# A change to a kernel

A Trainium2 kernel in raw Bass. Each change is traced through the code before it is run; then its result is given, and at the end why.

## The inputs

From the reference program:

~~~python
kernel_name = 'mk_cond_seq_d2_seqx_r2_78c132'
~~~

The reference program's inputs, by name, type and shape:

~~~text
x: float32 [4, 1024, 512]
cond_1024: float32 [4, 512]
L0_cond_ada_w: float32 [512, 3072]
L0_cond_ada_b: float32 [3072]
L0_cond_ssm_w1: float32 [512, 512]
L0_cond_ssm_b1: float32 [512]
L0_cond_ssm_w2: float32 [512, 512]
L0_cond_ssm_b2: float32 [512]
L0_cond_ff_w1: float32 [512, 1024]
L0_cond_ff_b1: float32 [1024]
L0_cond_ff_w2: float32 [1024, 512]
L0_cond_ff_b2: float32 [512]
L1_cond_ln_g: float32 [512]
L1_cond_ln_b: float32 [512]
L1_cond_Wg: float32 [512, 512]
L1_cond_bg: float32 [512]
L1_cond_Wb: float32 [512, 512]
L1_cond_bb: float32 [512]
L1_cond_Wqkv: float32 [1536, 512]
L1_cond_bqkv: float32 [1536]
L1_cond_Wp: float32 [512, 512]
L1_cond_bp: float32 [512]
L1_cond_W1: float32 [2048, 512]
L1_cond_b1: float32 [2048]
L1_cond_W2: float32 [512, 2048]
L1_cond_b2: float32 [512]
~~~

## The kernel

This version passes the check below. Parts that the changes do not touch are left out, as marked.

~~~python
from contextlib import ExitStack
from itertools import islice
import concourse.bass as bass
from concourse import mybir
P = 128
B, N, D = 4, 1024, 512
T = B * N
FF = 2 * D
H, HD = 16, 32
KT = D // P
FT = FF // P
CH = 512
NCH = T // CH
TT = CH // P
# ... lines 15 to 18 left out
RING = 3
# ... lines 20 to 24 left out
L0_EPS, L1_EPS = 1e-6, 1e-5
F32 = mybir.dt.float32
F32R = mybir.dt.float32r
ALU = mybir.AluOpType
# ... lines 29 to 38 stand in the diff
HI, LO = 0, 1
TERMS = ((HI, HI), (HI, LO), (LO, HI))
class Shared:
    pass
def add_bias(pe, sh, out):
    pe.matmul(out, sh.ones2[:], sh.bias_rows[:], start=True, stop=False)
def split_product(pe, out, stationary, moving, start, stop):
    for n, (a, b) in enumerate(TERMS):
        last = pe.matmul(out, stationary(a), moving(b), start=start and n == 0, stop=stop and n == len(TERMS) - 1)
    return last
def wait_apart(eng, passed, waits):
    for semaphore, value in waits:
        eng.wait_ge(semaphore, value)
    eng.sem_inc(passed, 1)
def early(nc, *specs):
    with ExitStack() as ctx:
        return [ctx.enter_context(nc.sbuf_tensor(*spec)) for spec in specs]
def load_stack_keys(eng, sh, ks, g, slot):
    for row, part in enumerate((HI, LO, HI)):
        src = sh.qk_d[1, part, g].rearrange("(j d) n -> d j n", d=HD)
        eng.dma_start(ks[HD * row:HD * (row + 1), slot].bitcast(F32), src).then_inc(sh.stack_loaded[slot], 16)
def load_stack_queries(eng, sh, qs, g, slot, half):
    for row, part in enumerate((HI, HI, LO)):
        src = sh.qk_d[0, part, g, :, half * CH:(half + 1) * CH].rearrange("(j d) n -> d j n", d=HD)
# ... lines 63 to 73 left out
def load_style(eng, sh, b):
    for i in range(2):
        eng.dma_start(sh.style[:, b % 2, i], sh.rows_d[2 + i, b].partition_broadcast(P)).then_inc(sh.st_loaded[b % 2], 16)
def project_chunk(pe, sh, s):
    a = sh.projection_a[s % A_RING]
    pe.wait_ge(sh.a_loaded[s % A_RING], 16 * KT * (s // A_RING + 1))
    for t in range(TT):
# ... lines 81 to 84 left out
        for k in range(KT):
            ins = split_product(pe, acc[:], lambda part: a[:, k, part, t * P:(t + 1) * P], lambda part: sh.wp[:, part, k, :], False, k == KT - 1)
        ins.then_inc(sh.p_done, 1)
def first_max(n):
    unit, keys = divmod(n, 2)
    half, u = divmod(unit, UNITS)
    return half, u, keys
def split_in_place(eng, sh, n):
# ... lines 93 to 110 stand in the diff
        stats = sb("su_stats", [P, TT, 6])
        mv = sb("su_mv", [P, TT, 2])
        ve = sb("su_ve", [P, TT])
        rstd = sb("su_rstd", [P, TT])
# ... lines 115 to 228 stand in the diff
            nc.gpsimd.memset(sh.eps[:, 0], L0_EPS)
            nc.gpsimd.memset(sh.eps[:, 1], L1_EPS).then_inc(ve_ready, 1)
            pool.wait_ge(mv_ready, TT)
# ... lines 232 to 250 stand in the diff
        def sem(name):
            return ctx.enter_context(nc.semaphore(name))
        x = sh.xa
        x1 = sb("l0_x1", [P, 2, TT, D])
# ... lines 255 to 278 stand in the diff
        f2_done = sem("l0_f2_done")
        gated = [sem("l0_l2_gated"), sem("l0_f2_gated")]
        x1_ready = sem("l0_x1_ready")
        x2_ready = sem("l0_x2_ready")
# ... lines 283 to 288 left out
        stats_ready = [sem("l0_stats1_ready"), sem("l0_stats2_ready")]
        mv_ready = [sem("l0_mv1_ready"), sem("l0_mv2_ready")]
        ve_ready = [sem("l0_ve1_ready"), sem("l0_ve2_ready")]
        rstd_ready = [sem("l0_rstd1_ready"), sem("l0_rstd2_ready")]
        ps = sh.ps
# ... lines 294 to 300 left out
        U_L1, U_T2, U_T1, U_F1 = 0, 4, 8, 12
        def uses(s, at):
            return at - U_T1 if s is None else KT + PER * s + at
        def before(s):
            return None if isinstance(s, int) and s == 0 else s - 1
        def banks(parity, flip):
            lo = 4 * ((parity + flip) % 2)
            return ps[lo:lo + 4]
        block = ctx.enter_context(nc.Block())
        @block.sync
        def _(sp):
            def load_x(s):
                sp.dma_start(x[:], x_v[s]).then_inc(x_loaded, 16)
            def load_gate(which, b):
                sp.dma_start(gate[:, which, :], sh.rows_d[1 - which, b].partition_broadcast(P)).then_inc(gate_loaded[which], 16)
                sp.dma_start(gated_bias[:, which, :], sh.rows_d[SPREAD.index((BIAS_MSA, BIAS_MLP)[which]), b].partition_broadcast(P)).then_inc(bias_loaded[which], 16)
            def step(s, parity, b_next, first, last):
# ... lines 318 to 322 left out
                if not first:
                    store(s - 1, 1 - parity)
                    if parity == 0 and not last:
                        load_gate(1, b_next)
            def store(s, slot):
                if isinstance(s, int) and s == NCH - 1:
                    for t in range(TT):
                        sp.wait_ge(x2_ready, TT * s + t + 1)
                        sp.dma_start(x2_v[s][:, t], x1[:, slot, t]).then_inc(x1_free, 16)
                    return
                sp.wait_ge(x2_ready, TT * (s + 1))
                sp.dma_start(x2_v[s], x1[:, slot]).then_inc(x1_free, 16)
# ... lines 335 to 345 stand in the diff
            step(NCH - 1, 1, None, False, True)
            sp.wait_ge(x1_ready, TT * NCH)
            sp.wait_ge(x1_free, 16 * NCH)
            sp.dma_start(x[:], x2_v[0]).then_inc(first_x2_loaded, 16)
            load_qkv(0)
            load_qkv(1)
            sp.wait_ge(f1_done, FT * NCH)
# ... lines 353 to 358 stand in the diff
            def turn(which, s, half):
                for t in range(TT):
                    if which == 1:
                        pe.wait_ge(xn_ready[which], TT * s + t + 1)
                    elif not (isinstance(s, int) and s == 0):
                        pe.wait_ge(xn_ready[which], TT * (s - 1) + t + 1)
                    for k in range(KT):
                        last = pe.transpose(half[k][:, t * P:(t + 1) * P], xn[which][:, t, k * P:(k + 1) * P], sh.ident[:])
                    last.then_inc(turned[which], 1)
# ... lines 368 to 373 left out
            def to_tokens(w, src, n_in, half, ready_from, done, between=None):
                def add(t, k):
                    return split_product(pe, half[t][:], lambda a: src[:, a, k, t * P:(t + 1) * P],
                                         lambda a: w[a][:, k, :], k == 0, k == n_in - 1)
                for k in range(n_in):
                    if between is not None and k == n_in // 2:
                        between()
                    pe.wait_ge(gt_hi, ready_from + k + 1)
                    pe.wait_ge(gt_lo, ready_from + k + 1)
# ... lines 383 to 385 left out
                for t in range(TT):
                    add(t, n_in - 2)
                    add(t, n_in - 1).then_inc(done, 1)
            def second_ff(s, half, at=U_F1, between=None):
                pe.wait_ge(gt_full, uses(s, at) + TT)
                to_tokens(fw2, hf, FT, half, uses(s, at), f2_done, between)
            def step(s, parity, first, last):
                a, b = banks(parity, 0), banks(parity, 1)
                pe.wait_ge(gt_hi, uses(before(s), U_T1) + KT)
                pe.wait_ge(gt_lo, uses(before(s), U_T1) + KT)
                for m in range(KT):
                    if not first:
# ... lines 398 to 407 stand in the diff
                if first:
                    pe.wait_ge(ff1_lo, 2)
# ... lines 410 to 416 stand in the diff
                    pe.wait_ge(gt_lo, uses(s, U_T2) + k + 1)
                    for m in range(4):
                        ins = split_product(pe, b[m][:], lambda h: fw1[h][:, k, m * P:(m + 1) * P],
                                            lambda h: ht[:, h, k, :], k == 0, k == KT - 1)
                        if k == KT - 1:
                            ins.then_inc(f1_done, 1)
                if last:
                    pe.wait_ge(x2_ready, TT * s)
                for m in range(4):
# ... lines 426 to 432 stand in the diff
                step(2 * k + 1, 1, False, False)
                step(2 * k + 2, 0, False, False)
            step(NCH - 1, 1, False, True)
            second_ff(NCH - 1, banks(0, 0), U_F1 - KT)
        @block.scalar
        def _(act):
            def slot_free(u):
                return [] if isinstance(u, int) and u < 2 else [(gt_hi, u - 1), (gt_lo, u - 1)]
            def affine(which, s, prev, b, half):
                for k in range(KT):
                    wait_apart(act, sh.act_passed, [(turned[which], TT * (s + 1))] + slot_free(uses(*prev) + k))
                    nc.scalar.activation(gt[:, k % 2, :], half[k][:], ACT.Identity,
                                         bias=sh.mod[:, 2 * which + 1, k, bass.ds(b, 1)],
                                         scale=sh.mod[:, 2 * which, k, bass.ds(b, 1)]).then_inc(gt_full, 1)
            def gelu(func, done, s, at, ms, col, halves):
                for n, m in enumerate(ms):
                    act.wait_ge(done, len(ms) * s + n + 1)
                    for semaphore, value in slot_free(uses(s, at) + n):
                        act.wait_ge(semaphore, value)
                    nc.scalar.activation(gt[:, n % 2, :], halves[n][:], func,
                                         bias=sh.cols[:, col + m:col + m + 1]).then_inc(gt_full, 1)
            def step(s, parity, b, b_next, last):
                lo, hi = banks(parity, 0), banks(parity, 1)
                gelu(ACT.Gelu, l1_done, s, U_L1, range(KT), C_B1, lo)
                if isinstance(s, int) and s == 0:
                    for n in range(2, 6):
                        act.wait_ge(ff_loaded[n - 2], 16)
                        nc.scalar.copy(sh.w0[:, HI, n, :], sh.w0_raw[:, LO, n, :]).then_inc(ff_hi, 1)
                affine(1, s, (s, U_T2), b, hi)
# ... lines 462 to 468 stand in the diff
                step(2 * k + 2, 0, k + 1, k + 1, False)
            step(NCH - 1, 1, B - 1, None, True)
            act.wait_ge(f1_done, FT * NCH)
            for c in range(3):
                act.wait_ge(qkv_loaded[c], 16)
                nc.scalar.copy(sh.w0[:, HI, c, :], sh.w0_raw[:, LO, c, :]).then_inc(qkv_hi, 1)
        @block.vector
        def _(dve):
            def hi_parts(u0, n, dst):
                for i in range(n):
                    dve.wait_ge(gt_full, u0 + i + 1)
                    nc.vector.tensor_copy(dst[:, HI, i, :], gt[:, i % 2, :]).then_inc(gt_hi, 1)
            def ln_stats(which, s, src):
                s = s - (1 - which)
                for t in range(TT):
                    nc.vector.bn_stats(stats[:, which, t, :], src[:, t, :]).then_inc(stats_ready[which], 1)
                for t in range(TT):
                    wait_apart(dve, sh.dve_passed, [(stats_ready[which], TT * s + t + 1)])
# ... lines 487 to 495 left out
            def residual(which, s, half, src, dst, done, ready):
                for t in range(TT):
# ... lines 498 to 501 left out
                    nc.vector.tensor_tensor(dst[:, t, :], half[t][:], src[:, t, :], ALU.add).then_inc(ready, 1)
# ... lines 503 to 505 left out
            def step(s, parity, b, b_prev, first, last):
                lo, hi = banks(parity, 0), banks(parity, 1)
                hi_parts(uses(s, U_L1), KT, ht)
                if first:
                    for n in range(2, 4):
                        dve.wait_ge(ff_hi, n - 1)
                        split_in_place(nc.vector, sh, n).then_inc(ff1_lo, 1)
                dve.wait_ge(gate_loaded[0], 16 * (b + 1))
                dve.wait_ge(x1_free, 16 * (s + 1))
                residual(0, s, hi, x, x1[:, parity], l2_done, x1_ready)
                dve.wait_ge(x1_ready, TT * (s + 1))
                ln_stats(1, s, x1[:, parity])
                ln_apply(1, s, x1[:, parity])
                if not last:
# ... lines 520 to 525 stand in the diff
                if not first:
                    second_residual(s - 1, 1 - parity, lo, b_prev)
                if not last:
# ... lines 529 to 535 stand in the diff
                step(2 * k + 2, 0, k + 1, k, False, False)
            step(NCH - 1, 1, B - 1, B - 1, False, True)
            for c in range(3):
                dve.wait_ge(qkv_hi, c + 1)
                split_in_place(nc.vector, sh, c)
# ... lines 541 to 545 left out
        def _(pool):
            def lo_parts(u0, n, dst):
                for i in range(n):
                    pool.wait_ge(gt_hi, u0 + i + 1)
                    nc.gpsimd.tensor_tensor(dst[:, LO, i, :], gt[:, i % 2, :], dst[:, HI, i, :].bitcast(F32),
                                            ALU.subtract).then_inc(gt_lo, 1)
            def inv_std(which, s, eps=0):
                s = s - (1 - which)
                pool.wait_ge(mv_ready[which], TT * (s + 1))
                nc.gpsimd.tensor_tensor(ve[:, which, :], mv[:, which, :, 1], sh.eps[:, eps], ALU.add).then_inc(ve_ready[which], 1)
                pool.wait_ge(ve_ready[which], s + 1)
                nc.gpsimd.tensor_tensor(rstd[:, which, :], ve[:, which, :], sh.minus_half[:], ALU.pow).then_inc(rstd_ready[which], 1)
            def add_gated_bias(which, s, b, tokens):
                pool.wait_ge(bias_loaded[which], 16 * (b + 1))
                if which == 1:
                    pool.wait_ge(xn_ready[1], TT * (s + 1))
                elif not (isinstance(s, int) and s == 0):
                    pool.wait_ge(xn_ready[0], TT * s)
                for t in range(TT):
                    nc.gpsimd.tensor_tensor(tokens[:, t, :], tokens[:, t, :], gated_bias[:, which, :], ALU.add).then_inc(biased[which], 1)
# ... lines 566 to 571 stand in the diff
                add_gated_bias(0, s, b, x)
                if first:
                    split_ff2(4)
                else:
                    add_gated_bias(1, s - 1, b_prev, x1[:, 1 - parity])
                inv_std(1, s)
# ... lines 578 to 589 stand in the diff
                step(2 * k + 2, 0, k + 1, k, False)
            step(NCH - 1, 1, B - 1, B - 1, True)
            add_gated_bias(1, NCH - 1, B - 1, x1[:, 1])
            inv_std(0, NCH, eps=1)
def qkv_stage(nc, sh):
    with ExitStack() as ctx:
        def sb(name, shape, dt=F32):
            return ctx.enter_context(nc.sbuf_tensor(name, shape, dt))
        def sem(name):
            return ctx.enter_context(nc.semaphore(name))
# ... lines 600 to 603 left out
        nt = sb("qk_nt", [P, 2, 2, KT, CH], F32R)
        gt = sb("qk_gt", [P, KT, CH])
# ... lines 606 to 608 left out
        stats = sb("qk_stats", [P, TT, 6])
        mv = sb("qk_mv", [P, TT, 2])
        ve = sb("qk_ve", [P, TT])
        rstd = sb("qk_rstd", [P, TT])
        x_loaded = [sem("qk_x_loaded0"), sem("qk_x_loaded1")]
        stats_ready, mv_ready = sem("qk_stats_ready"), sem("qk_mv_ready")
        ve_ready, rstd_ready = sem("qk_ve_ready"), sem("qk_rstd_ready")
        xn_ready = sem("qk_xn_ready")
        turned = sem("qk_turned")
        gt_full, gt_hi, gt_lo = sem("qk_gt_full"), sem("qk_gt_hi"), sem("qk_gt_lo")
# ... lines 619 to 624 left out
        ps = sh.ps
# ... lines 626 to 654 left out
        def _(pe):
            def turn(s, lo=0):
                if lo is not None:
                    pe.wait_ge(qk_lo, lo)
                for t in range(TT):
                    pe.wait_ge(xn_ready, TT * s + t + 1)
                    for k in range(KT):
                        last = pe.transpose(ps[k][:, t * P:(t + 1) * P], xn[:, t, k * P:(k + 1) * P], sh.ident[:])
                    last.then_inc(turned, 1)
# ... lines 664 to 678 left out
            def step(s, parity, last):
                maxima = iter(range(FIRST_MAXIMA))
                first = isinstance(s, int) and s == 0
                if first:
                    pe.wait_ge(gt_full, KT)
                for k in range(KT if first else 0):
                    pe.wait_ge(gt_hi, k + 1)
                    pe.wait_ge(gt_lo, k + 1)
                    for m in range(KT):
                        ins = split_product(pe, ps[m][:], lambda a: w[:, a, 0, k, m * P:(m + 1) * P],
# ... lines 689 to 693 left out
                for m in range(KT if first else 0, NM):
                    if m >= KT and not (isinstance(s, int) and s == 0):
                        pe.wait_ge(v_ready, TT * (s - 1) + m - KT + 1)
                    for k in range(KT):
                        ins = split_product(pe, ps[m][:], lambda a: w[:, a, m // KT, k, (m % KT) * P:(m % KT + 1) * P],
# ... lines 699 to 777 left out
            def hi_parts(s, parity):
                for k in range(KT):
                    dve.wait_ge(gt_full, KT * s + k + 1)
                    nc.vector.tensor_copy(nt[:, parity, HI, k, :], gt[:, k, :]).then_inc(gt_hi, 1)
# ... lines 782 to 840 left out
            def lo_parts(s, parity):
                for k in range(KT):
                    pool.wait_ge(gt_hi, KT * s + k + 1)
                    nc.gpsimd.tensor_tensor(nt[:, parity, LO, k, :], gt[:, k, :],
                                            nt[:, parity, HI, k, :].bitcast(F32), ALU.subtract).then_inc(gt_lo, 1)
# ... lines 846 to 853 left out
def attention_stage(nc, sh, wp_t):
    with ExitStack() as ctx:
        def sb(name, shape, dt=F32):
            return ctx.enter_context(nc.sbuf_tensor(name, shape, dt))
        def sem(name):
            return ctx.enter_context(nc.semaphore(name))
        STEPS = QH * KC
        PAIRS = STEPS // 2
        SWITCH = PAIRS - LEAD
# ... lines 863 to 866 left out
        DC = CH // PARTS
        ROWS = P // HG
        DW = CH // ROWS
        x01, a23, a01, x23, sh.style = early(nc, *PROJECTION_TILES)
        sh.projection_a = [a01[:, 0], a01[:, 1], a23[:, 0], a23[:, 1]]
        sh.projection_x = [x01[:, 0], x01[:, 1], x23[:, 0], x23[:, 1]]
# ... lines 873 to 1241 left out
        def sb(name, shape, dt=F32):
            return ctx.enter_context(nc.sbuf_tensor(name, shape, dt))
        def sem(name):
            return ctx.enter_context(nc.semaphore(name))
# ... lines 1246 to 1249 left out
        stats = sb("o_stats", [P, TT, 6])
        mv = sb("o_mv", [P, 2, TT, 2])
        ve = sb("o_ve", [P, TT])
        rstd = sb("o_rstd", [P, 2, TT])
        x_loaded, st_loaded = sh.x_loaded, sh.st_loaded
        p_done, h1_ready = sh.p_done, sh.h1_ready
        stats_ready, mv_ready = sem("o_stats_ready"), sem("o_mv_ready")
        ve_ready, rstd_ready = sem("o_ve_ready"), sem("o_rstd_ready")
# ... lines 1258 to 1360 left out
def build(nc, x, cond_t, ada_w, wg_t, wb_t, row_bias, lngb, colpack, biasrows, neg_mask, ident, w1, w2, fw1, fw2, wqkv, wp_t, y,
          stages=5):
    with ExitStack() as ctx:
        sh = Shared()
        def sb(name, shape, dt=F32):
            return ctx.enter_context(nc.sbuf_tensor(name, shape, dt))
        sh.psum = ctx.enter_context(nc.psum_tensor("banks", [P, 8, CH], F32))
        sh.ps = [sh.psum[:, i] for i in range(8)]
        sh.ident = sb("ident_sb", [P, P])
        sh.cols = sb("cols", [P, NCOL])
        sh.mod = sb("mod", [P, len(TURNED), KT, B])
        sh.ones2 = sb("ones2", [P, P], F32R)
        sh.bias_rows = sb("bias_rows", [P, D], F32R)
        sh.minus_half = sb("minus_half", [P, TT])
        sh.eps = sb("eps", [P, 2, TT])
# ... lines 1376 to 1381 stand in the diff
        sh.x2_d = nc.dram_tensor("x2_scratch", [T, D], F32, kind="Internal").ap()
        sh.qk_d = nc.dram_tensor("qk_scratch", [2, 2, G, P, N], F32, kind="Internal").ap()
        sh.v_d = nc.dram_tensor("v_scratch", [G, P, KC, P], F32, kind="Internal").ap()
        sh.rden_d = nc.dram_tensor("rden_scratch", [QH, HG, CH], F32, kind="Internal").ap()
        sh.at_d = nc.dram_tensor("attn_scratch", [G, QH, P, 2, CH], F32, kind="Internal").ap()
        weights = [w1.rearrange("(k p) n -> p k n", p=P), w2.rearrange("(k p) n -> p k n", p=P)]
        weights += [fw1[256 * i:256 * (i + 1)].rearrange("(k p) n -> p k n", p=P) for i in range(2)]
        weights += [fw2[512 * i:512 * (i + 1)].rearrange("(k p) n -> p k n", p=P) for i in range(2)]
        sh.stack_loaded = [ctx.enter_context(nc.semaphore(f"stack_loaded{i}")) for i in range(RING)]
        sh.a_loaded, sh.x_loaded, sh.st_loaded = ([ctx.enter_context(nc.semaphore(f"o_{n}_loaded{i}")) for i in range(size)]
                                                  for n, size in (("a", A_RING), ("x", A_RING), ("st", 2)))
        sh.out_free = [ctx.enter_context(nc.semaphore(f"at_out_free{i}")) for i in range(QH)]
        sh.p_done, sh.h1_ready = (ctx.enter_context(nc.semaphore("o_" + n)) for n in ("p_done", "h1_ready"))
        sh.early_qs, sh.early_ks = early(nc, ("early_qs", [P, RING, QH, HG, CH], F32R), ("early_ks", [P, RING, HG, N], F32R))
        with ExitStack() as l0:
            with nc.sbuf_tensor("l0_weights_raw", [P, 2, 6, 2048], F32) as raw:
                sh.w0_raw = raw
            sh.w0 = l0.enter_context(nc.sbuf_tensor("l0_weights", [P, 2, 6, 2048], F32R))
            sh.xa = l0.enter_context(nc.sbuf_tensor("chunk_in", [P, TT, D], F32))
            sh.xn2 = l0.enter_context(nc.sbuf_tensor("tokens_normed", [P, TT, D], F32))
            with ExitStack() as first:
# ... lines 1403 to 1411 stand in the diff
                qkv_stage(nc, sh)
        with nc.sbuf_tensor("wp_raw", [P, 2, KT, D], F32, side="right") as raw:
            sh.wp_raw = raw[:, LO]
        sh.wp = ctx.enter_context(nc.sbuf_tensor("wp", [P, 2, KT, D], F32R, side="right"))
# ... lines 1416 to 1419 left out
def layout(i):
# ... lines 1421 to 1423 left out
    cols = lambda v: v.reshape(-1, P).T
# ... lines 1425 to 1456 left out
~~~

## The check

Each version is built for the chip and then run in the instruction-level simulator with its race detector on. The run must end, and the outputs must be finite and agree with the reference within bounds. A version can fail by a data race, a semaphore race, a deadlock, NaN or inf, wrong values, a read of memory that it has not written, or a refusal by the build. The simulator fills memory that was never written with NaN and refuses most reads of bytes that still belong to an earlier tile. The race detector takes semaphore waits and drains, with what follows from them, as order. Queue order serves between TensorE's matmuls and transposes, except in the row-tile case below; on another engine it does not order a compute instruction's write after an earlier compute instruction's read, whatever the distance. It also counts as data races, when nothing orders them, two engines on one PSUM bank and 32-partition quadrant, reads included; two matmuls from different row tiles of one tiling mode into one bank and quadrant; and two Pool instructions in which different Q7 cores both read or both write the same 16 partitions, the cores being counted from each operand's start partition. A wait on an engine's compute instruction covers its earlier compute instructions. Most reads of SBUF or PSUM bytes last written under another tensor's name are refused, padding included.

## Change 1, to the kernel above

~~~diff
--- before.py
+++ after.py
@@ -29,10 +29,10 @@
 ACT = mybir.ActivationFunctionType
 AX = mybir.AxisListType
 SHIFT_MSA, SCALE_MSA, GATE_MSA, SHIFT_MLP, SCALE_MLP, GATE_MLP, GAMMA, BETA, SLN_S, SLN_T, BIAS_MSA, BIAS_MLP = range(12)
-ROW_ORDER = (GAMMA, BETA, SHIFT_MSA, SCALE_MSA, SHIFT_MLP, SCALE_MLP, GATE_MSA, GATE_MLP)
+ROW_ORDER = (SHIFT_MSA, SCALE_MSA, GATE_MSA, SHIFT_MLP, SCALE_MLP)
+LATE_ROWS = (GATE_MLP, GAMMA, BETA)
 TURNED = (SCALE_MSA, SHIFT_MSA, SCALE_MLP, SHIFT_MLP, SLN_S, SLN_T)
 SPREAD = (GATE_MLP, GATE_MSA, SLN_S, SLN_T, BIAS_MLP, BIAS_MSA)
-SPREAD_ORDER = (SLN_S, SLN_T, GATE_MSA, BIAS_MSA, GATE_MLP, BIAS_MLP)
 C_B1, C_FB1, C_BQ, C_BK = 0, KT, KT + FT, KT + FT + KT
 NCOL = KT + FT + 2 * KT
 R_B2, R_FB2, R_BV, R_BP = range(4)
@@ -93,18 +93,15 @@
     return eng.tensor_tensor(sh.w0[:, LO, n, :], sh.w0_raw[:, LO, n, :], sh.w0[:, HI, n, :].bitcast(F32), ALU.subtract)
 def raw_weight(sh, weights, n):
     return sh.w0_raw[:, LO, n, :].rearrange("p (k n) -> p k n", n=weights[n].shape[-1])
-def setup_stage(nc, sh, x_in, cond_t, ada_w, wg_t, wb_t, row_bias, lngb, colpack, neg_mask, ident_in, weights):
+def setup_stage(nc, sh, x_in, cond_t, ada_w, row_bias, colpack, neg_mask, ident_in, weights):
     with ExitStack() as ctx:
         def sb(name, shape, dt=F32):
             return ctx.enter_context(nc.sbuf_tensor(name, shape, dt))
         def sem(name):
             return ctx.enter_context(nc.semaphore(name))
-        SLOTS = 4
-        mod_w = sb("mod_w", [P, SLOTS, KT, D])
-        cond = sb("cond", [P, KT, B])
-        silu = sb("silu", [P, KT, B])
-        rows = sb("rows", [B, 12, D])
-        lngb4 = sb("lngb4", [B, 2, D])
+        NROWS = len(ROW_ORDER)
+        mod_w = sb("mod_w", [P, NROWS, KT, D])
+        rows = sb("rows", [B, NROWS + 1, D])
         br_raw = sb("br_raw", [2, D])
         br_hi = sb("br_hi", [2, D], F32R)
         mask2 = sb("su_mask2", [2, 1])
@@ -115,114 +112,140 @@
         cond_loaded = sem("su_cond_loaded")
         consts_loaded = sem("su_consts_loaded")
         x_loaded = sem("su_x_loaded")
-        stats_ready, mv_ready = sem("su_stats_ready"), sem("su_mv_ready")
-        ve_ready, rstd_ready = sem("su_ve_ready"), sem("su_rstd_ready")
+        mv_ready = sem("su_mv_ready")
+        ve_ready = sem("su_ve_ready")
         xn_ready = sem("su_xn_ready")
-        mod_w_loaded = [sem(f"su_mod_w_loaded{i}") for i in range(SLOTS)]
+        mod_w_loaded = [sem(f"su_mod_w_loaded{i}") for i in range(NROWS)]
         raw_loaded = [sem(f"su_raw_loaded{i}") for i in range(2)]
         silu_ready = sem("su_silu_ready")
         row_ps_ready = sem("su_row_ps_ready")
         rows_ready = sem("su_rows_ready")
-        gb_step = sem("su_gb_step")
         bias_gated = sem("su_bias_gated")
         turned_ready = sem("su_turned_ready")
         mod_ready = sem("su_mod_ready")
         w_hi = sem("su_w_hi")
         w_lo = sem("su_w_lo")
-        br_step = sem("su_br_step")
-        rows_stored = sem("su_rows_stored")
-        ps = sh.ps
-        def raw_view(n):
-            return raw_weight(sh, weights, n)
+        dve_step = sem("su_dve_step")
+        rows_stored = sh.rows_stored
+        ps, gt, nt = sh.ps, sh.gt, sh.nt
+        ROW_BANKS = 3
         block = ctx.enter_context(nc.Block())
         @block.sync
         def _(sp):
-            for n in range(8):
-                if n >= SLOTS:
-                    sp.wait_ge(row_ps_ready, n - SLOTS + 1)
-                row = ROW_ORDER[n]
-                src = ada_w[:, row * D:(row + 1) * D] if row < 6 else (wg_t if row == GAMMA else wb_t)
-                sp.dma_start(mod_w[:, n % SLOTS], src.rearrange("(k p) n -> p k n", p=P)).then_inc(mod_w_loaded[n % SLOTS], 16)
-                if n in (4, 5):
-                    sp.dma_start(raw_view(n - 4), weights[n - 4]).then_inc(raw_loaded[n - 4], 16)
+            def load_row(n):
+                sp.dma_start(mod_w[:, n], ada_w[:, n * D:(n + 1) * D].rearrange("(k p) n -> p k n", p=P)).then_inc(mod_w_loaded[n], 16)
+            def load_weight(n):
+                sp.dma_start(raw_weight(sh, weights, n), weights[n]).then_inc(raw_loaded[n], 16)
+            load_row(SHIFT_MSA)
+            load_row(SCALE_MSA)
+            sp.dma_start(sh.xa[:], x_in[0:CH].rearrange("(t p) d -> p t d", p=P)).then_inc(x_loaded, 16)
+            load_row(GATE_MSA)
+            load_weight(0)
+            load_row(SHIFT_MLP)
+            load_row(SCALE_MLP)
+            load_weight(1)
         @block.scalar
         def _(act):
-            act.dma_start(cond[:], cond_t).then_inc(cond_loaded, 16)
-            act.dma_start(rows[:, 0:8, :], row_bias.partition_broadcast(B)).then_inc(consts_loaded, 16)
-            act.dma_start(lngb4[:], lngb.partition_broadcast(B)).then_inc(consts_loaded, 16)
+            act.dma_start(sh.cond, cond_t).then_inc(cond_loaded, 16)
+            act.dma_start(rows[:, 0:NROWS, :], row_bias[0:NROWS].partition_broadcast(B)).then_inc(consts_loaded, 16)
+            act.dma_start(sh.ident[:], ident_in).then_inc(consts_loaded, 16)
+            act.dma_start(rows[:, NROWS, :], sh.biasrows_in[R_B2].partition_broadcast(B)).then_inc(consts_loaded, 16)
             act.dma_start(sh.cols[:], colpack).then_inc(consts_loaded, 16)
-            act.dma_start(rows[:, BIAS_MSA:BIAS_MLP + 1, :], sh.biasrows_in[R_B2:R_FB2 + 1].partition_broadcast(B)).then_inc(consts_loaded, 16)
             act.dma_start(br_raw[:], sh.biasrows_in[R_BP].partition_broadcast(2)).then_inc(consts_loaded, 16)
             act.dma_start(mask2[:], neg_mask).then_inc(consts_loaded, 16)
-            act.dma_start(sh.ident[:], ident_in).then_inc(consts_loaded, 16)
-            act.dma_start(sh.xa[:], x_in[0:CH].rearrange("(t p) d -> p t d", p=P)).then_inc(x_loaded, 16)
             act.wait_ge(cond_loaded, 16)
-            nc.scalar.activation(silu[:], cond[:], ACT.Silu).then_inc(silu_ready, 1)
-            for n in range(2):
-                act.wait_ge(raw_loaded[n], 16)
-                nc.scalar.copy(sh.w0[:, HI, n, :], sh.w0_raw[:, LO, n, :]).then_inc(w_hi, 1)
+            nc.scalar.activation(sh.silu, sh.cond, ACT.Silu).then_inc(silu_ready, 1)
+            act.wait_ge(raw_loaded[0], 16)
+            nc.scalar.copy(sh.w0[:, HI, 0, :], sh.w0_raw[:, LO, 0, :]).then_inc(w_hi, 1)
+            act.wait_ge(mod_ready, 1)
+            act.wait_ge(sh.turned1, TT)
+            for k in range(KT):
+                if k >= 2:
+                    act.wait_ge(sh.gt_hi, k - 1)
+                    act.wait_ge(sh.gt_lo, k - 1)
+                nc.scalar.activation(gt[:, k % 2, :], ps[4 + k][:], ACT.Identity, bias=sh.mod[:, 1, k, 0:1],
+                                     scale=sh.mod[:, 0, k, 0:1]).then_inc(sh.gt_full, 1)
+            act.wait_ge(raw_loaded[1], 16)
+            nc.scalar.copy(sh.w0[:, HI, 1, :], sh.w0_raw[:, LO, 1, :]).then_inc(w_hi, 1)
         @block.tensor
         def _(pe):
-            def turn_rows():
-                pe.wait_ge(rows_ready, 6)
-                pe.wait_ge(gb_step, 3)
-                pe.wait_ge(consts_loaded, 7 * 16)
-                for i, row in enumerate(TURNED):
+            def row(n):
+                pe.wait_ge(mod_w_loaded[n], 16)
+                if n >= ROW_BANKS:
+                    pe.wait_ge(rows_ready, n - ROW_BANKS + 1)
+                for k in range(KT):
+                    last = pe.matmul(ps[n % ROW_BANKS][0:B, :], sh.silu[:, k, :], mod_w[:, n, k, :], start=k == 0, stop=k == KT - 1)
+                last.then_inc(row_ps_ready, 1)
+            def turn_rows(which, ready):
+                pe.wait_ge(rows_ready, ready)
+                for i in (2 * which, 2 * which + 1):
                     for k in range(KT):
                         at = (i * KT + k) * B
-                        last = pe.transpose(ps[0][:, at:at + B], rows[:, row, k * P:(k + 1) * P], sh.ident[0:B, 0:B])
+                        last = pe.transpose(ps[3][:, at:at + B], rows[:, TURNED[i], k * P:(k + 1) * P], sh.ident[0:B, 0:B])
                 last.then_inc(turned_ready, 1)
-            pe.wait_ge(cond_loaded, 16)
-            for n, row in enumerate(ROW_ORDER):
-                if n == 2:
-                    pe.wait_ge(silu_ready, 1)
-                if n == 7:
-                    turn_rows()
-                pe.wait_ge(mod_w_loaded[n % SLOTS], 16 * (n // SLOTS + 1))
-                act_t = silu if row < 6 else cond
+            pe.wait_ge(silu_ready, 1)
+            row(SHIFT_MSA)
+            row(SCALE_MSA)
+            pe.wait_ge(consts_loaded, 6 * 16)
+            turn_rows(0, 2)
+            row(GATE_MSA)
+            for t in range(TT):
+                pe.wait_ge(xn_ready, t + 1)
                 for k in range(KT):
-                    last = pe.matmul(ps[n][0:B, :], act_t[:, k, :], mod_w[:, n % SLOTS, k, :], start=k == 0, stop=k == KT - 1)
-                last.then_inc(row_ps_ready, 1)
+                    last = pe.transpose(ps[4 + k][:, t * P:(t + 1) * P], sh.xn1[:, t, k * P:(k + 1) * P], sh.ident[:])
+                last.then_inc(sh.turned1, 1)
+            row(SHIFT_MLP)
+            row(SCALE_MLP)
+            turn_rows(1, NROWS)
         @block.vector
         def _(dve):
-            nc.vector.memset(sh.ones2[:].bitcast(F32), 0.0).then_inc(br_step, 1)
-            nc.vector.memset(sh.bias_rows[:].bitcast(F32), 0.0).then_inc(br_step, 1)
-            dve.wait_ge(br_step, 2)
+            def finish_row(n):
+                dve.wait_ge(row_ps_ready, n + 1)
+                one = 1.0 if n in (SCALE_MSA, SCALE_MLP) else 0.0
+                nc.vector.scalar_tensor_tensor(rows[:, n, :], ps[n % ROW_BANKS][0:B, :], one, rows[:, n, :], ALU.add, ALU.add).then_inc(rows_ready, 1)
+            def take_turned(which):
+                cols = slice(2 * which * KT * B, 2 * (which + 1) * KT * B)
+                dve.wait_ge(turned_ready, which + 1)
+                nc.vector.tensor_copy(sh.mod[:].rearrange("p a k b -> p (a k b)")[:, cols], ps[3][:, cols]).then_inc(mod_ready, 1)
+            def hi_part(k):
+                dve.wait_ge(sh.gt_full, k + 1)
+                nc.vector.tensor_copy(nt[:, HI, k, :], gt[:, k % 2, :]).then_inc(sh.gt_hi, 1)
+            def low_weight(n):
+                dve.wait_ge(w_hi, n + 1)
+                split_in_place(nc.vector, sh, n).then_inc(w_lo, 1)
+            nc.vector.memset(sh.ones2[:].bitcast(F32), 0.0).then_inc(dve_step, 1)
+            nc.vector.memset(sh.bias_rows[:].bitcast(F32), 0.0).then_inc(dve_step, 1)
+            dve.wait_ge(dve_step, 2)
             nc.vector.memset(sh.ones2[0:2].bitcast(F32), 1.0)
-            dve.wait_ge(consts_loaded, 7 * 16)
-            nc.vector.tensor_copy(br_hi[:], br_raw[:]).then_inc(br_step, 1)
-            dve.wait_ge(br_step, 3)
+            dve.wait_ge(consts_loaded, 6 * 16)
+            nc.vector.tensor_copy(br_hi[:], br_raw[:]).then_inc(dve_step, 1)
+            dve.wait_ge(dve_step, 3)
             nc.vector.scalar_tensor_tensor(sh.bias_rows[0:2], br_hi[:].bitcast(F32), mask2[:, 0:1], br_raw[:], ALU.mult, ALU.add)
+            finish_row(SHIFT_MSA)
             dve.wait_ge(x_loaded, 16)
             for t in range(TT):
-                nc.vector.bn_stats(stats[:, t, :], sh.xa[:, t, :]).then_inc(stats_ready, 1)
+                nc.vector.bn_stats(stats[:, t, :], sh.xa[:, t, :]).then_inc(dve_step, 1)
             for t in range(TT):
-                dve.wait_ge(stats_ready, t + 1)
+                dve.wait_ge(dve_step, 3 + t + 1)
                 nc.vector.bn_aggr(mv[:, t, :], stats[:, t, :]).then_inc(mv_ready, 1)
-            dve.wait_ge(rstd_ready, 1)
+            finish_row(SCALE_MSA)
+            take_turned(0)
+            dve.wait_ge(ve_ready, 3)
             for t in range(TT):
                 nc.vector.tensor_scalar(sh.xn1[:, t, :], sh.xa[:, t, :], mv[:, t, 0:1], rstd[:, t:t + 1],
                                         ALU.subtract, ALU.mult).then_inc(xn_ready, 1)
-            for n, row in enumerate(ROW_ORDER):
-                if n in (5, 7):
-                    w = (n - 5) // 2
-                    dve.wait_ge(w_hi, w + 1)
-                    split_in_place(nc.vector, sh, w).then_inc(w_lo, 1)
-                dve.wait_ge(row_ps_ready, n + 1)
-                one = 1.0 if row in (SCALE_MSA, SCALE_MLP) else 0.0
-                nc.vector.scalar_tensor_tensor(rows[:, row, :], ps[n][0:B, :], one, rows[:, row, :], ALU.add, ALU.add).then_inc(rows_ready, 1)
-                if row in (GATE_MSA, GATE_MLP):
-                    bias = BIAS_MSA if row == GATE_MSA else BIAS_MLP
-                    dve.wait_ge(rows_ready, n + 1)
-                    nc.vector.tensor_tensor(rows[:, bias, :], rows[:, bias, :], rows[:, row, :], ALU.mult).then_inc(bias_gated, 1)
-                if n == 1:
-                    dve.wait_ge(rows_ready, 2)
-                    nc.vector.tensor_tensor(rows[:, SLN_S, :], rows[:, GAMMA, :], lngb4[:, 0, :], ALU.mult).then_inc(gb_step, 1)
-                    nc.vector.tensor_tensor(rows[:, SLN_T, :], rows[:, GAMMA, :], lngb4[:, 1, :], ALU.mult).then_inc(gb_step, 1)
-                    dve.wait_ge(gb_step, 2)
-                    nc.vector.tensor_tensor(rows[:, SLN_T, :], rows[:, SLN_T, :], rows[:, BETA, :], ALU.add).then_inc(gb_step, 1)
-            dve.wait_ge(turned_ready, 1)
-            nc.vector.tensor_copy(sh.mod[:].rearrange("p a k b -> p (a k b)"), ps[0][:, 0:len(TURNED) * KT * B]).then_inc(mod_ready, 1)
+            finish_row(GATE_MSA)
+            dve.wait_ge(rows_ready, GATE_MSA + 1)
+            nc.vector.tensor_tensor(rows[:, NROWS, :], rows[:, NROWS, :], rows[:, GATE_MSA, :], ALU.mult).then_inc(bias_gated, 1)
+            low_weight(0)
+            hi_part(0)
+            hi_part(1)
+            finish_row(SHIFT_MLP)
+            hi_part(2)
+            hi_part(3)
+            finish_row(SCALE_MLP)
+            take_turned(1)
+            low_weight(1)
         @block.gpsimd
         def _(pool):
             nc.gpsimd.memset(sh.minus_half[:], -0.5)
@@ -232,19 +255,18 @@
             pool.wait_ge(ve_ready, 1)
             nc.gpsimd.tensor_tensor(ve[:], mv[:, :, 1], sh.eps[:, 0], ALU.add).then_inc(ve_ready, 1)
             pool.wait_ge(ve_ready, 2)
-            nc.gpsimd.tensor_tensor(rstd[:], ve[:], sh.minus_half[:], ALU.pow).then_inc(rstd_ready, 1)
-            pool.wait_ge(gb_step, 3)
-            for row in SPREAD_ORDER:
-                if row in ROW_ORDER:
-                    pool.wait_ge(rows_ready, ROW_ORDER.index(row) + 1)
-                elif row in (BIAS_MSA, BIAS_MLP):
-                    pool.wait_ge(bias_gated, 1 if row == BIAS_MSA else 2)
-                pool.dma_start(sh.rows_d[SPREAD.index(row)], rows[:, row, :]).then_inc(rows_stored, 16)
-            pool.wait_ge(rows_stored, 16 * len(SPREAD))
-            pool.wait_ge(mod_ready, 1)
-            pool.wait_ge(xn_ready, TT)
+            nc.gpsimd.tensor_tensor(rstd[:], ve[:], sh.minus_half[:], ALU.pow).then_inc(ve_ready, 1)
+            pool.wait_ge(rows_ready, GATE_MSA + 1)
+            pool.dma_start(sh.rows_d[SPREAD.index(GATE_MSA)], rows[:, GATE_MSA, :]).then_inc(rows_stored, 16)
+            pool.wait_ge(bias_gated, 1)
+            pool.dma_start(sh.rows_d[SPREAD.index(BIAS_MSA)], rows[:, NROWS, :]).then_inc(rows_stored, 16)
+            for k in range(KT):
+                pool.wait_ge(sh.gt_hi, k + 1)
+                nc.gpsimd.tensor_tensor(nt[:, LO, k, :], gt[:, k % 2, :], nt[:, HI, k, :].bitcast(F32), ALU.subtract).then_inc(sh.gt_lo, 1)
+            pool.wait_ge(rows_stored, 32)
+            pool.wait_ge(mod_ready, 2)
             pool.wait_ge(w_lo, 2)
-def l0_stage(nc, sh, x_in, weights, wqkv):
+def l0_stage(nc, sh, x_in, ada_w, wg_t, wb_t, row_bias, lngb, weights, wqkv):
     with ExitStack() as ctx:
         def sb(name, shape, dt=F32):
             return ctx.enter_context(nc.sbuf_tensor(name, shape, dt))
@@ -255,24 +277,28 @@
         nt = sh.nt
         xn = [sh.xn1, sh.xn2]
         ht = sb("l0_ht", [P, 2, KT, CH], F32R)
+        with nc.sbuf_tensor("l0_hf_raw", [P, 4, KT, D], F32) as raw:
+            mod_w, rows = raw[:, 0:3], raw[0:B, 3]
         hf = sb("l0_hf", [P, 2, FT, CH], F32R)
-        gt = sb("l0_gt", [P, 2, CH])
+        gt = sh.gt
+        LATE_BIAS = 3
+        sln = x1[0:B, 1]
         gate = sb("l0_gate", [P, 2, D])
         gated_bias = sb("l0_gated_bias", [P, 2, D])
         stats = sb("l0_stats", [P, 2, TT, 6])
         mv = sb("l0_mv", [P, 2, TT, 2])
-        ve = sb("l0_ve", [P, 2, TT])
-        rstd = sb("l0_rstd", [P, 2, TT])
+        ve = rstd = mv[:, :, :, 1]
         x_loaded = sem("l0_x_loaded")
         gate_loaded = [sem("l0_gate_msa_loaded"), sem("l0_gate_mlp_loaded")]
         bias_loaded = [sem("l0_bias_msa_loaded"), sem("l0_bias_mlp_loaded")]
         biased = [sem("l0_x_biased"), sem("l0_x1_biased")]
         xn_ready = [sem("l0_xn1_ready"), sem("l0_xn2_ready")]
-        turned = [sem("l0_t1_done"), sem("l0_t2_done")]
+        turned = [sh.turned1, sem("l0_t2_done")]
         turned_taken = [sem("l0_t1_taken"), sem("l0_t2_taken")]
-        gt_full = sem("l0_gt_full")
-        gt_hi = sem("l0_gt_hi")
-        gt_lo = sem("l0_gt_lo")
+        gt_full, gt_hi, gt_lo = sh.gt_full, sh.gt_hi, sh.gt_lo
+        late_loaded = sem("l0_late_loaded")
+        late_ps_ready, late_ready = sem("l0_late_ps_ready"), sem("l0_late_ready")
+        late_stored, late_step, sln_loaded = sh.late_stored, sem("l0_late_step"), sem("l0_sln_loaded")
         l1_done = sem("l0_l1_done")
         l2_done = sem("l0_l2_done")
         f1_done = sem("l0_f1_done")
@@ -335,11 +361,27 @@
             def load_qkv(c):
                 dst = sh.w0_raw[:, LO, c, :].rearrange("p (k n) -> p k n", k=KT)
                 sp.dma_start(dst, wqkv[c].rearrange("(k p) n -> p k n", p=P)).then_inc(qkv_loaded[c], 16)
+            def load_late_rows():
+                for n, src in enumerate((ada_w[:, GATE_MLP * D:(GATE_MLP + 1) * D], wg_t, wb_t)):
+                    sp.dma_start(mod_w[:, n], src.rearrange("(k p) n -> p k n", p=P)).then_inc(late_loaded, 16)
+                for n, row in enumerate(LATE_ROWS):
+                    sp.dma_start(rows[:, n], row_bias[row].partition_broadcast(B)).then_inc(late_loaded, 16)
+                sp.dma_start(rows[:, LATE_BIAS], sh.biasrows_in[R_FB2].partition_broadcast(B)).then_inc(late_loaded, 16)
+                sp.dma_start(sln[:, 0:2], lngb.partition_broadcast(B)).then_inc(late_loaded, 16)
+            def load_turned_style():
+                with nc.allow_non_contiguous_dma(reason="a few rows, turned"):
+                    for i, row in enumerate((SLN_S, SLN_T)):
+                        for k in range(KT):
+                            src = sh.rows_d[SPREAD.index(row), :, k * P:(k + 1) * P].rearrange("b p -> p b")
+                            sp.dma_start(sh.mod[:, 4 + i, k, :], src).then_inc(sln_loaded, 16)
             load_gate(0, 0)
-            load_gate(1, 0)
+            load_late_rows()
             for n in range(2, 6):
                 sp.dma_start(raw_weight(sh, weights, n), weights[n]).then_inc(ff_loaded[n - 2], 16)
             step(0, 0, None, True, False)
+            sp.wait_ge(late_stored, 16 * 4)
+            load_gate(1, 0)
+            load_turned_style()
             with sp.Fori(0, 3) as k:
                 step(2 * k + 1, 1, k + 1, False, False)
                 step(2 * k + 2, 0, k + 1, False, False)
@@ -353,6 +395,7 @@
             load_qkv(2)
             store(NCH - 1, 1)
             sp.wait_ge(first_x2_loaded, 16)
+            sp.wait_ge(sln_loaded, 16 * 2 * KT)
             sp.wait_ge(x1_free, 16 * (NCH - 1 + TT + 2))
         @block.tensor
         def _(pe):
@@ -398,10 +441,19 @@
                         pe.wait_ge(gt_full, uses(before(s), U_F1) + m + 1)
                     to_features(w1, nt, KT, [m], [a[m]], l1_done)
                 to_tokens(w2, ht, KT, b, uses(s, U_L1), l2_done)
+                def late_rows():
+                    pe.wait_ge(gt_full, uses(s, U_L1) + KT)
+                    for n, row in enumerate(LATE_ROWS):
+                        pe.wait_ge(late_loaded, 16 * 8)
+                        for k in range(KT):
+                            ins = pe.matmul(a[n][0:B, :], (sh.silu if row == GATE_MLP else sh.cond)[:, k, :], mod_w[:, n, k, :],
+                                            start=k == 0, stop=k == KT - 1)
+                        ins.then_inc(late_ps_ready, 1)
                 def turn_ln2():
                     pe.wait_ge(x1_ready, TT * (s + 1))
                     turn(1, s, b)
                 if first:
+                    late_rows()
                     turn_ln2()
                 else:
                     second_ff(before(s), a, between=turn_ln2)
@@ -410,7 +462,9 @@
                 pe.wait_ge(gt_full, uses(s, U_T2) + KT)
                 for k in range(KT):
                     if k == KT // 2 and not last:
-                        if not first:
+                        if first:
+                            pe.wait_ge(late_ready, len(LATE_ROWS))
+                        else:
                             pe.wait_ge(x2_ready, TT * s)
                         turn(0, s + 1, a)
                     pe.wait_ge(gt_hi, uses(s, U_T2) + k + 1)
@@ -426,7 +480,6 @@
                     if not last:
                         pe.wait_ge(gt_full, uses(s, U_T1) + m + 1)
                     to_features(fw1, ht, KT, [4 + m], [a[m]], f1_done)
-            turn(0, 0, banks(0, 1))
             step(0, 0, True, False)
             pe.wait_ge(ff2_lo, 2)
             with pe.Fori(0, 3) as k:
@@ -462,7 +515,6 @@
                 if not last:
                     affine(0, s + 1, (s, U_T1), b_next, lo)
                 gelu(ACT.Gelu_apprx_tanh, f1_done, s, U_F1 - (KT if last else 0), range(FT), C_FB1, hi + lo)
-            affine(0, 0, (None, U_T1), 0, banks(0, 1))
             step(0, 0, 0, 0, False)
             with act.Fori(0, 3) as k:
                 step(2 * k + 1, 1, k, k + 1, False)
@@ -520,6 +572,11 @@
                     dve.wait_ge(x_loaded, 16 * (s + 1))
                     ln_stats(0, s + 1, x)
                 hi_parts(uses(s, U_T2), KT, ht)
+                if first:
+                    dve.wait_ge(late_loaded, 16 * 8)
+                    for n in range(len(LATE_ROWS)):
+                        dve.wait_ge(late_ps_ready, n + 1)
+                        nc.vector.tensor_tensor(rows[:, n], lo[n][0:B, :], rows[:, n], ALU.add).then_inc(late_ready, 1)
                 if not last:
                     dve.wait_ge(l1_done, KT * (s + 1))
                     ln_apply(0, s + 1, x)
@@ -529,7 +586,6 @@
                     hi_parts(uses(s, U_T1), KT, nt)
                 hi_parts(uses(s, U_F1 - (KT if last else 0)), FT, hf)
             nc.vector.memset(ve[:], 0.0).then_inc(x1_free, 32)
-            hi_parts(uses(None, U_T1), KT, nt)
             step(0, 0, 0, None, True, False)
             with dve.Fori(0, 3) as k:
                 step(2 * k + 1, 1, k, k, False, False)
@@ -566,6 +622,20 @@
             def split_ff2(n):
                 pool.wait_ge(ff_hi, n - 1)
                 split_in_place(nc.gpsimd, sh, n).then_inc(ff2_lo, 1)
+            def finish_late_rows():
+                gate_mlp, gamma, beta, bias = (rows[:, n] for n in range(4))
+                pool.wait_ge(late_ready, len(LATE_ROWS))
+                pool.dma_start(sh.rows_d[SPREAD.index(GATE_MLP)], gate_mlp).then_inc(late_stored, 16)
+                nc.gpsimd.tensor_tensor(bias, bias, gate_mlp, ALU.mult).then_inc(late_step, 1)
+                nc.gpsimd.tensor_tensor(sln[:, 2], gamma, sln[:, 0], ALU.mult).then_inc(late_step, 1)
+                nc.gpsimd.tensor_tensor(sln[:, 3], gamma, sln[:, 1], ALU.mult).then_inc(late_step, 1)
+                pool.wait_ge(late_step, 1)
+                pool.dma_start(sh.rows_d[SPREAD.index(BIAS_MLP)], bias).then_inc(late_stored, 16)
+                pool.wait_ge(late_step, 3)
+                nc.gpsimd.tensor_tensor(sln[:, 3], sln[:, 3], beta, ALU.add).then_inc(late_step, 1)
+                pool.dma_start(sh.rows_d[SPREAD.index(SLN_S)], sln[:, 2]).then_inc(late_stored, 16)
+                pool.wait_ge(late_step, 4)
+                pool.dma_start(sh.rows_d[SPREAD.index(SLN_T)], sln[:, 3]).then_inc(late_stored, 16)
             def step(s, parity, b, b_prev, last):
                 first = isinstance(s, int) and s == 0
                 lo_parts(uses(s, U_L1), KT, ht)
@@ -578,12 +648,18 @@
                 if not last:
                     inv_std(0, s + 1)
                 lo_parts(uses(s, U_T2), KT, ht)
+                if first:
+                    finish_late_rows()
                 if not last:
                     lo_parts(uses(s, U_T1), KT, nt)
                 if first:
                     split_ff2(5)
-                lo_parts(uses(s, U_F1 - (KT if last else 0)), FT, hf)
-            lo_parts(uses(None, U_T1), KT, nt)
+                if first:
+                    lo_parts(uses(s, U_F1), KT, hf)
+                    pool.wait_ge(late_stored, 16 * 4)
+                    lo_parts(uses(s, U_F1) + KT, KT, hf[:, :, KT:])
+                else:
+                    lo_parts(uses(s, U_F1 - (KT if last else 0)), FT, hf)
             step(0, 0, 0, None, False)
             with pool.Fori(0, 3) as k:
                 step(2 * k + 1, 1, k, k, False)
@@ -1376,6 +1452,11 @@
         sh.e_done, sh.max_done, sh.mrow_turned, sh.maxima_joined, sh.negt_hi, sh.negt_taken, sh.negm_loaded = (
             ctx.enter_context(nc.semaphore("at_" + name))
             for name in ("e_done", "max_done", "mrow_turned", "maxima_joined", "negt_hi", "negt_taken", "negm_loaded"))
+        sh.rows_stored = ctx.enter_context(nc.semaphore("su_rows_stored"))
+        sh.late_stored = ctx.enter_context(nc.semaphore("l0_late_stored"))
+        sh.cond, sh.silu = sh.mod[:, 4], sh.mod[:, 5]
+        sh.gt_full, sh.gt_hi, sh.gt_lo, sh.turned1 = (ctx.enter_context(nc.semaphore("l0_" + name))
+                                                      for name in ("gt_full", "gt_hi", "gt_lo", "t1_done"))
         sh.act_passed, sh.dve_passed, sh.pe_passed, sh.sp_passed = (ctx.enter_context(nc.semaphore(f"{e}_passed")) for e in ("act", "dve", "pe", "sp"))
         sh.biasrows_in = biasrows
         sh.rows_d = nc.dram_tensor("rows_scratch", [len(SPREAD), B, D], F32, kind="Internal").ap()
@@ -1403,9 +1484,10 @@
                 with nc.sbuf_tensor("l0_nt_raw", [P, 2, TT, D], F32) as raw:
                     sh.xn1 = raw[:, LO]
                 sh.nt = first.enter_context(nc.sbuf_tensor("l0_nt", [P, 2, KT, CH], F32R))
-                setup_stage(nc, sh, x, cond_t, ada_w, wg_t, wb_t, row_bias, lngb, colpack, neg_mask, ident, weights)
+                sh.gt = first.enter_context(nc.sbuf_tensor("l0_gt", [P, 2, CH], F32))
+                setup_stage(nc, sh, x, cond_t, ada_w, row_bias, colpack, neg_mask, ident, weights)
                 if stages >= 2:
-                    l0_stage(nc, sh, x, weights, wqkv)
+                    l0_stage(nc, sh, x, ada_w, wg_t, wb_t, row_bias, lngb, weights, wqkv)
             sh.mrow = ctx.enter_context(nc.sbuf_tensor("at_mrow", [P, QH, 2, UNITS], F32, side="right"))
             sh.neg_t = ctx.enter_context(nc.sbuf_tensor("at_neg_t", [UNITS, 2, P], F32, side="right"))
             if stages >= 3:
~~~

### Trace

1. Hunks in order.
- Constants: `ROW_ORDER` becomes rows 0..4, and `LATE_ROWS` is (5, 6, 7).
- Setup: `mod_w` gets five slots, `rows` is [B,6,D], and new semaphores appear. SP, ACT, PE, DVE and Pool are rewritten, and the first LN turn, affine and hi/lo split move in from l0.
- l0: `l0_hf_raw` lies under `hf`, `sln` in `x1[0:B, 1]`, and `ve = rstd = mv[..., 1]`. Late rows run on SP, PE (bank set a), DVE and Pool.
- l0, continued: the prologue turn, affine, hi_parts and lo_parts are removed. Pool splits its step-0 F1 `lo_parts`.
- build: `sh.cond`/`sh.silu` are `mod[:, 4]`/`mod[:, 5]`, `sh.gt` and the gt semaphores are shared, and arguments change.

2. Setup load counts. ACT issues rows, ident, rows[5], cols, br_raw and mask2 on `consts_loaded`: 6 increments of 16, and both waits ask for 96. x, cond, each `mod_w` slot and each raw weight have their own semaphores, each awaited at 16. `row_bias[0:5]` keeps row numbers equal to slots, since SHIFT_MSA..SCALE_MLP are 0..4. `rows[:, 5]` takes R_B2, the old BIAS_MSA source. These counts agree.

3. Setup progress. PE does rows 0 and 1, then turn_rows(0) at `rows_ready` 2. DVE does finish_row(0), stats (`dve_step` 4..7, waits 4..7), finish_row(1) and take_turned(0), then waits `ve_ready` 3. Pool supplies eps 1, add 2, pow 3 after `mv_ready` 4. PE row 2 has no slot wait, and its x transposes follow `xn_ready`. ACT waits `mod_ready` 1 and `turned1` 4, then fills gt slots 0 and 1. For k=2 it needs hi 1 and lo 1. Pool gives lo after `rows_ready` 3 and `bias_gated` 1, both reached before hi_part(0). PE row 3 wants `rows_ready` 1 and row 4 wants 2. turn_rows(1) wants 5, after finish_row(4). low_weight(1) wants `w_hi` 2, after ACT's fourth affine. No cycle.

4. Setup PSUM. Could turn_rows(1) write bank 3 under take_turned(0)'s read? `rows_ready` 5 comes from a DVE instruction later than that copy, and such a wait covers it. Bank 0 is reused by row 3 after finish_row(0), bank 1 by row 4 after finish_row(1). Banks 4..7 are read by ACT only after all four token turns, while PE is back in banks 0, 1 and 3. Each pair is separated.

5. `sh.xn1` is the second half of `l0_nt_raw`, the bytes of `nt[:, LO]`. Does Pool's LO write hit unread xn1? The chain is PE transposes, `turned1` 4, ACT `gt_full`, DVE `gt_hi`, then Pool. The transposes are finished. DVE writes only the HI half. PE's later reads under `nt` see bytes written under that name.

6. `cond` and `silu` in mod. take_turned writes columns 0..2·KT·B and then up to 4·KT·B, so indices 0..3 only. Indices 4 and 5 survive until l0. There `load_turned_style` overwrites them after `late_stored` 64, which follows `late_ready` 3, which follows `late_ps_ready` 3. The PE reads are done. It makes 2·KT = 8 DMAs, and 128 is awaited at the end. `rows_d[..., k*P:]` read as "b p -> p b" is [P,B], matching `mod[:, 4+i, k, :]`, inside an allow-non-contiguous scope.

7. Counters across the stages. The setup chunk brings `gt_full`, `gt_hi`, `gt_lo` and `turned1` to 4. uses(None, U_T1)=0, so PE's step-0 wait for 4 is met. uses(0, U_L1)=4 continues, and affine(0, 1) waits `turned` 8. All match the removed prologue. `sh.gt` is the same tensor, so its slots keep their name.

8. Late loads: 3 weights, 3 biases, the R_FB2 row and lngb make 8, so 128 is right on PE and DVE. The raw is 4·4·512·4 = 32768 bytes, and `hf` is 2·8·512·4 = 32768. raw[0:2] lies under hf HI, raw[2] under LO 0..3 and raw[3] under LO 4..7.
- DVE writes HI after its own `late_ps_ready` 3 waits, so mod_w 0 and 1 are consumed.
- Pool writes LO 0..3 after `late_ready` 3, so mod_w 2 is consumed.
- LO 4..7 hold `rows`. Pool waits `late_stored` 64 first, and its own reads are covered by `late_step` 1, 3 and 4.
KT is even, so `gt[:, i % 2]` keeps parity in the second call. Closed.

9. Late banks. Step 0 has a = ps[0:4]. late_rows waits `gt_full` uses(0,U_L1)+4 = 8, so ACT has read all of a. DVE adds `lo[n]`, also ps[0:4]. PE next writes a in turn(0, 1, a), now after `late_ready` 3. Meanwhile PE writes b. DVE has one PSUM and one SBUF tensor input, both at partition 0. This is legal and ordered.

10. `sln` in x1 slot 1. Is it overwritten early, since `x1_free` starts at 32 and step 1's DVE wait for 32 passes at once? residual(0, 1) also waits `l2_done`, and PE reaches that only after `gt_lo` values Pool posts after waiting `late_stored` 64. The DMA reads of `sln[:, 2]` and `sln[:, 3]` have ended. lngb arrives before `late_loaded` 128, and Pool learns of it through `late_ready`. Closed.

11. Pool late math. bias·gate, gamma·lngb[0] and gamma·lngb[1] post `late_step` 1..3, the beta add waits 3, and its DMA waits 4. Four stores make 64. All operands start at partition 0, so one core serves them. The values equal the old SLN_S, SLN_T and BIAS_MLP.

12. `ve = rstd = mv[:, :, :, 1]`. Pool's add and pow work in place with `ve_ready` between. Could bn_aggr of the next chunk collide? The mean beside it was already read by the same ln_apply, which also needs rstd, so the old ordering covers it. ln_apply's own lines are left out. The initial `memset(ve[:])` against the first bn_aggr: DVE waits `x1_free` 16 before residual(0, 0), and only the memset can have met it. Ordered.

13. SP order. load_gate(1, 0) now follows step(0) and `late_stored`. Its first users are second_residual(0) and add_gated_bias(1, 0), both in step 1. Step 0 does not need it. PE, DVE and Pool in step 0 wait only on DMAs issued earlier. No loop of waits.

14. Space. Setup was 32768+64+64+24576+4096 = 61568 bytes and is now 40960+12288+4096 (gt) = 57344. l0 loses `ve` and `rstd`. Fits.

15. No fault found. The riskiest new access is Pool's write of hf LO 4..7 over the late rows, closed by `pool.wait_ge(late_stored, 16 * 4)`. The sln slot comes next, closed by the gt_lo chain. The remaining risk lies in left-out lines. The forecast is a pass.

Verdict before the run: it passes the check (chance of passing: 84 in 100).

### Result

The version passed the check. It also gave the right result on a Trainium2 chip.

## Why change 1 passed

A near version failed with a data race:

~~~text
RaceCondition: Single-core race (core 0)
WRITE(l0_hf) without proper synchronization with prior op READ(l0_hf_raw) that updates l0_late_stored to 16, but this WRITE only waited on l0_late_stored >= 0. The prior op is SDMA packets on SWDGE queue 0 (qPoolDynamic) engines 0,1,2,3 (#2 on engine 0).
Prior Instruction I-3347 :  PL DMACopy wait:S[l0_late_ready]>=3 out=[dt.float32@rows_scratch_set:[[512, 4], [1, 512]]] in=[dt.float32@l0_hf_raw_set+6144:[[8192, 4], [1, 512]]] queue=qPoolDynamic mode=Copy oob_is_err=True cce_op=AluOpType.bypass single_packet=False ant_dge_precooked=False  update:S[l0_late_stored]+=16
[cut]
~~~

From that version to this one (the hunks that bear on the fault; 9 others are left out):

~~~diff
--- before.py
+++ after.py
@@ -656,5 +655,10 @@
                 if first:
                     split_ff2(5)
-                lo_parts(uses(s, U_F1 - (KT if last else 0)), FT, hf)
+                if first:
+                    lo_parts(uses(s, U_F1), KT, hf)
+                    pool.wait_ge(late_stored, 16 * 4)
+                    lo_parts(uses(s, U_F1) + KT, KT, hf[:, :, KT:])
+                else:
+                    lo_parts(uses(s, U_F1 - (KT if last else 0)), FT, hf)
             step(0, 0, 0, None, False)
             with pool.Fori(0, 3) as k:
~~~

The easiest place to break is the late-row scratch. `rows = raw[0:B, 3]` shares bytes with `hf` LO blocks 4..7, since each `raw` quarter is 2048 floats and `hf` is [2, 8, 512]. Pool stores `gate_mlp` and `bias` from there by DMA, then overwrites the bytes with `lo_parts` of F1. Issue order on the Pool queue does not show that a DMA has finished reading. By the Trainium skill (DMA page), the full completion count does.

`finish_late_rows` makes four stores of 16, and step 0 now runs `pool.wait_ge(late_stored, 16 * 4)` between the first `KT` blocks and `hf[:, :, KT:]`. The first four blocks cover `mod_w[:, 2]`, whose matmul reads end before `late_ready` reaches 3.

The near version had a single `lo_parts(...)` call over `FT` with no such wait. Its message names the pair: WRITE(l0_hf) against the read of `l0_hf_raw` at offset 6144 = 3 * 2048 by I-3347, the `gate_mlp` store, with `l0_late_stored` waited only to >= 0. The split and the wait order that pair.

The same wait also stands behind reuse of `sln` in `x1` slot 1, through Pool's later `gt_lo` increments.

The trace in hindsight. Step 8 decided it: it placed `rows` under LO 4..7 and closed the overwrite with the `late_stored` wait of 64, the very wait missing from the near version. Step 10 takes the `l2_done` wait inside `residual` from left-out lines, and step 12 rests partly on the unprinted `ln_apply`. The pass settles both for the simulator, and the chip run gave the right result.

To carry over. When scratch rows that DMAs store to DRAM lie under a buffer written later, find which blocks of the later buffer cover them and check that the writer is ordered behind the completion of those stores (here by a wait for their full count, the writer's own or one that reaches it through later increments), even when the same engine issued them.
